# A change to a kernel

A Trainium2 kernel in raw Bass. Each change is traced through the code before it is run; then its result is given, and at the end why.

## The inputs

From the reference program:

~~~python
kernel_name = 'mk_xattn_seq_d1_seqx_r2_51e4e8'
~~~

The reference program's inputs, by name, type and shape:

~~~text
x: float32 [4, 2048, 640]
ctx_768: float32 [4, 154, 384]
L0_xattn_Wq: float32 [640, 640]
L0_xattn_Wk: float32 [384, 640]
L0_xattn_Wv: float32 [384, 640]
L0_xattn_Wq_ca: float32 [4, 640]
L0_xattn_Wk_ca: float32 [384, 640]
L0_xattn_Wv_ca: float32 [384, 640]
L0_xattn_Wout: float32 [640, 640]
L0_xattn_b_out: float32 [640]
~~~

## The kernel

This version passes the check below. Parts that the changes do not touch are left out, as marked.

~~~python
from contextlib import ExitStack
import numpy as np
import concourse.bass as bass
from concourse import mybir
F32 = mybir.dt.float32
F32R = mybir.dt.float32r
ACT = mybir.ActivationFunctionType
ALU = mybir.AluOpType
AX_X = mybir.AxisListType.X
B, S, HID = 4, 2048, 640
HEADS, DH = 8, 80
CAD, TOK, CTX = 384, 4, 154
KEYS = CTX - TOK
SCALE = float(DH) ** -0.5
P = 128
KT = HID // P
CT = CAD // P
CHUNK = 512
CHUNKS = S // CHUNK
ST = CHUNK // P
NST = S // P
VW = DH + 1
REM = KEYS - P
GRP = 4
HT = HEADS * TOK
HALF = HID // 2
BH = B * HT
ROW_OF = np.linspace(0, CAD - 1, S).astype(np.int64)
WIN0 = [int(ROW_OF[CHUNK * i]) for i in range(CHUNKS)]
WIN = max(int(ROW_OF[CHUNK * i + CHUNK - 1]) - WIN0[i] + 1 for i in range(CHUNKS))
TILE_HEADS = [[h for h in range(HEADS) if h * DH < (j + 1) * P and (h + 1) * DH > j * P] for j in range(KT)]
PAIRS = [(j, h) for j in range(KT) for h in TILE_HEADS[j]]
PAIR_AT = {jh: n for n, jh in enumerate(PAIRS)}
BANK_HEADS = [[0, 1, 2], [3, 4, 5], [6, 7]]
def score_runs():
    runs = []
    for bank, heads in enumerate(BANK_HEADS):
        for j in range(KT):
            own = [h for h in TILE_HEADS[j] if h in heads]
            if own:
                runs.append((bank, j, own[0], len(own)))
    return runs
RUNS = score_runs()
SLOTS = S // P
def turns():
    order = [("x", 0, kt) for kt in range(KT)] + [("q", 0, j) for j in range(KT)]
    for s in range(SLOTS):
        c, t = divmod(s, ST)
        ahead = c + 1 < CHUNKS
        if t == ST - 1 and ahead:
            order += [("q", c + 1, j) for j in range(KT)]
        order += [("p", s, part) for part in range(3)]
        if ahead:
            order += [("x", c + 1, kt) for kt in X_EARLY[t] + X_LATE[t]]
            if t == GATHER_AT:
                order.append(("gather", c + 1))
        if s == 0:
            order.append(("gather", 0))
        order += [("o", s, 0), ("o", s, 1)]
    used, copied, use, bank = [0, 0], [0, 0], {}, 1
    for name in order:
        bank = name[2] if name[0] == "o" else 1 - bank
        use[name] = (bank, used[bank], copied[bank])
        used[bank] += 1
        copied[bank] += name[0] != "o"
    return use, used, copied
X_EARLY = [[], [0], [2], []]
X_LATE = [[], [1], [3, 4], []]
GATHER_AT = 1
T_USE, T_USED, T_COPIED = turns()
T_HIGH = {}
for _use in T_USE:
    if _use[0] in "xq":
        T_HIGH[_use] = len(T_HIGH)
T_HIGHS = len(T_HIGH)
START = 1
GX = CHUNKS * KT
RUNG = 16
DIFF = TOK - 1
YW = HEADS * DIFF
SW = YW + 1
GYW = YW + TOK
PHASES, GROUPS = 2, 4
UNITS = CHUNKS * CT * GROUPS
M_BANKS = 3
T_BANK = 2
E_BUFS = 3
E_W = GROUPS * CAD
# ... lines 89 to 106 left out
class Steps:
    def __init__(self, eng, sem, rounds, per_round):
        self.eng, self.sem, self.base, self.per_round, self.n = eng, sem, rounds * per_round, per_round, 0
    def done(self, instruction):
        instruction.then_inc(self.sem, 1)
        self.n += 1
        self.eng.wait_ge(self.sem, self.base + self.n)
    def close(self):
        assert self.n == self.per_round, (self.n, self.per_round)
def cross_attention(nc, x, ctx, Wq, Wk, Wv, Wq_ca, Wk_ca, Wv_ca, Wout, b_out,
                    c_ident, c_head_of, c_block_of, c_pick, c_rem_of, c_last_row, c_hi_lo, c_spread, out):
    with ExitStack() as stack:
        def sb(name, shape, dt=F32):
            return stack.enter_context(nc.sbuf_tensor(name, shape, dt))
        def sem(name):
            return stack.enter_context(nc.semaphore(name))
# ... lines 123 to 128 left out
        vw2_b = sb("vw2_b", [3 * HT + 2, HID], F32R)
        vw2_all = nc.dram_tensor("vw2_all", (3, B * HT, HID), F32, kind="Internal").ap()
        gyw_b = sb("gyw_b", [P, len(PAIRS), GYW])
        gyw_all = nc.dram_tensor("gyw_all", (B, P, len(PAIRS) * GYW), F32, kind="Internal").ap()
        xc = sb("xc", [P, 2 * ST, HID])
        xt_h, xt_l = sb("xt_h", [P, KT, CHUNK], F32R), sb("xt_l", [P, KT, CHUNK], F32R)
        y_all = sb("y_all", [P, NST, HEADS, SW + 7])
        y_flat = y_all[:, :, :, :].rearrange("p s h n -> p (s h n)")
        wk = y_flat[:, 0:CT * HID].rearrange("p (k n) -> p k n", k=CT)
        wv = y_flat[:, CT * HID:2 * CT * HID].rearrange("p (k n) -> p k n", k=CT)
        ca_rows4 = sb("ca_rows4", [TOK, CAD])
        ctx_in = sb("ctx_in", [P, 2, CAD])
        ca_hl = sb("ca_hl", [P, 2, CT, TOK])
        cst = sb("cst", [P, CT, PHASES, P])
        ca_mat = sb("ca_mat", [P, PHASES, CAD], F32R)
# ... lines 144 to 166 left out
        work = sb("work", [P, E_BUFS * E_W])
# ... lines 168 to 179 left out
        xt = work[:, 0:KT * CHUNK].rearrange("p (k s) -> p k s", k=KT)
# ... lines 181 to 199 left out
        ps_t = stack.enter_context(nc.psum_tensor("ps_t", [P, 2, 512], F32))
        ps_s = stack.enter_context(nc.psum_tensor("ps_s", [P, 3, 512], F32))
        ps_w = stack.enter_context(nc.psum_tensor("ps_w", [P, 3, 512], F32))
# ... lines 203 to 214 left out
            sem("kv_in"), sem("enc_full"), sem("enc_ready"), sem("kv_full"), sem("keys_ready"),
            sem("vals_ready"), sem("v_rem_in"))
        keys_high = sem("keys_high")
        y_ones = sem("y_ones")
        xc_in = [sem("xc_in0"), sem("xc_in1")]
        cst_base, ca_base_full, ca_base_ready = sem("cst_base"), sem("ca_base_full"), sem("ca_base_ready")
        gx_turned, xt_copied, gx_used, y_copied, g_split, gt_full, g_ready = (
            sem("gx_turned"), sem("xt_copied"), sem("gx_used"), sem("y_copied"), sem("g_split"), sem("gt_full"),
            sem("g_ready"))
        max_full, max_free, cst_max, ca_full, ca_ready = (
            sem("max_full"), sem("max_free"), sem("cst_max"), sem("ca_full"), sem("ca_ready"))
        sc_full, w_ready, w_used, sums_full, ssum_ready, z_full, z_done = (
            sem("sc_full"), sem("w_ready"), sem("w_used"), sem("sums_full"), sem("ssum_ready"), sem("z_full"),
# ... lines 228 to 231 left out
        t_full, t_free = [sem("t_full0"), sem("t_full1")], [sem("t_free0"), sem("t_free1")]
# ... lines 233 to 239 left out
        SETUP_LOADS = 12
        KV_LOADS = 6
        block = stack.enter_context(nc.Block())
        def bank_of(use):
            return T_USE[use][0]
        def filled(b, use):
            return b * T_USED[T_USE[use][0]] + T_USE[use][1] + 1
        def before(b, use):
            return START + b * T_COPIED[T_USE[use][0]] + T_USE[use][2]
        def copied(b, use):
            return before(b, use) + 1
        gx_banks = [ps_t[:, 0, :], ps_t[:, 1, :]]
# ... lines 252 to 254 left out
        def gy(bank):
            return ps_w[:, bank, 0:2 * HEADS * GYW].rearrange("p (t h n) -> p t h n", t=2, h=HEADS)
        def unit(u):
            phase, v = divmod(u, UNITS)
            q, v = divmod(v, CT * GROUPS)
            ct, r = divmod(v, GROUPS)
            return phase, q, ct, r, ps_s[:, u % M_BANKS, :]
        @block.sync
        def _(sp):
            sp.dma_start(ident[:, :], c_ident).then_inc(su_wq_in, 16)
            sp.dma_start(stage_w, Wq.rearrange("(k p) n -> p k n", p=P)).then_inc(su_wq_in, 16)
            sp.dma_start(wk, Wk_ca.rearrange("(k p) n -> p k n", p=P)).then_inc(su_in, 16)
            sp.dma_start(wv, Wv_ca.rearrange("(k p) n -> p k n", p=P)).then_inc(su_in, 16)
            sp.wait_ge(kv2_ready, 1)
            sp.dma_start(stage_w, Wout.rearrange("(k p) n -> p k n", p=P)).then_inc(su_wout_in, 16)
            sp.wait_ge(gyw_out, 16)
            with sp.Fori(0, B) as b:
                sp.wait_ge(s2_ready, START + b)
                sp.dma_start(gyw_b[:, :, :].rearrange("p n k -> p (n k)"),
                             gyw_all[bass.ds(b, 1)].rearrange("a p n -> p (a n)")).then_inc(kv_in, 16)
                sp.dma_start(wk, Wk.rearrange("(k p) n -> p k n", p=P)).then_inc(kv_in, 16)
                sp.dma_start(wv, Wv.rearrange("(k p) n -> p k n", p=P)).then_inc(kv_in, 16)
                sp.dma_start(ctx_in[:, 0, :], ctx[bass.ds(b, 1), 0:P, :].rearrange("a p n -> p (a n)")).then_inc(kv_in, 16)
                sp.dma_start(ctx_in[0:REM, 1, :],
                             ctx[bass.ds(b, 1), P:KEYS, :].rearrange("a p n -> p (a n)")).then_inc(kv_in, 16)
                sp.dma_start(ca_rows4[:, :],
                             ctx[bass.ds(b, 1), KEYS:CTX, :].rearrange("a p n -> p (a n)")).then_inc(kv_in, 16)
                def load_x(i, k):
                    sp.dma_start(xc[:, k * ST:(k + 1) * ST, :],
                                 x_rows[bass.ds(b * CHUNKS + i, 1)].rearrange("a p t n -> p (a t) n")).then_inc(xc_in[k], 16)
                sp.wait_ge(y_ready, START + b * NST)
                sp.wait_ge(wo_ready, 1)
                load_x(0, 0)
                load_x(1, 1)
                for i in range(2, CHUNKS):
                    sp.wait_ge(gx_turned, b * GX + (i - 1) * KT)
                    load_x(i, i % 2)
                sp.wait_ge(vw2_out, 16 * 3)
                for r in range(3):
                    sp.dma_start(vw2_b[r * HT:(r + 1) * HT, :].bitcast(F32), vw2_all[r, bass.ds(b * HT, HT), :]).then_inc(vw2_in, 16)
                sp.wait_ge(vals_ready, b + 1)
                for q in range(GRP):
                    sp.dma_start(v_rem[q * REM:(q + 1) * REM, :, q, 0:DH],
                                 v_tail[:, :].rearrange("p (r q d) -> p r q d", r=2, q=GRP)[:, :, q, :]).then_inc(v_rem_in, 16)
                for i in range(2):
                    sp.wait_ge(gx_turned, b * GX + (i + 3) * KT)
                    load_x(i, i)
                for c in range(CHUNKS):
                    if c:
                        sp.wait_ge(t_full[bank_of(("gather", c - 1))], filled(b, ("gather", c - 1)))
                    sp.dma_start(pick[:, :], c_pick[c]).then_inc(pick_in, 16)
                    if 1 <= c < CHUNKS - 1:
                        sp.wait_ge(y_ready, START + b * SLOTS + c * ST)
                        load_x(c + 1, (c + 1) % 2)
        @block.tensor
        def _(pe):
            def mm(out, lhs, rhs, start, stop):
                return nc.tensor.matmul(out, lhs, rhs, start=start, stop=stop, skip_group_check=True)
            def mm3(out, lhs_h, lhs_l, rhs_h, rhs_l, start, stop):
                mm(out, lhs_h, rhs_h, start, False)
                mm(out, lhs_h, rhs_l, False, False)
                return mm(out, lhs_l, rhs_h, False, stop)
            def turned(out, in_):
                k = in_.shape[0]
                return nc.tensor.transpose(out, in_, ident[0:k, 0:k])
            pe.wait_ge(su_wq_in, 16 * 2)
            def turn_wq(dst, j):
                for k in range(KT):
                    last = turned(dst[:, k * P:(k + 1) * P], stage_w[:, k, j * P:(j + 1) * P])
                return last
# ... lines 325 to 356 left out
            def turn_x(k, kt, bank, full):
                for t in range(ST):
                    last = turned(bank[:, t * P:(t + 1) * P], xc[:, k * ST + t, kt * P:(kt + 1) * P])
                last.then_inc(full, 1)
            with pe.Fori(0, B) as b:
# ... lines 362 to 383 left out
                def turn_base(a):
                    for c in range(CT):
                        last = turned(ps_w[:, a, c * P:(c + 1) * P], cst[:, c, a, :])
                    last.then_inc(ca_base_full, 1)
                def products(i, kt):
                    pe.wait_ge(xt_copied, b * GX + i * KT + kt + 1)
                    if kt == 0 and i == 0:
                        pe.wait_ge(ca_base_ready, PHASES * (b + 1))
                    if kt == 0 and i:
                        pe.wait_ge(y_copied, (b * CHUNKS + i) * 2)
                    h0, hs, n0 = TILE_HEADS[kt][0], len(TILE_HEADS[kt]), PAIR_AT[(kt, TILE_HEADS[kt][0])]
                    for t in range(ST):
                        at = t % 2 * HEADS * GYW + h0 * GYW
                        last = mm(ps_w[:, t // 2, at:at + hs * GYW], xt[:, kt, t * P:(t + 1) * P],
                                  gyw_b[:, n0:n0 + hs, :].rearrange("p n k -> p (n k)"), kt == 0 and t % 2 == 0, kt == KT - 1)
                    last.then_inc(gx_used, 1)
                def turn_g(i):
                    pe.wait_ge(g_split, (b * CHUNKS + i + 1) * 2)
                    if i:
                        pe.wait_ge(g_ready, b * CHUNKS + i)
                    for t in range(ST):
                        last = turned(ps_w[:, 2, t * P:(t + 1) * P], gst[:, t, :, :].rearrange("p h k -> p (h k)"))
                    last.then_inc(gt_full, 1)
                def max_unit(u):
# ... lines 408 to 411 left out
                        pe.wait_ge(keys_ready, b + 1)
                    if phase == 0 and ct == 0 and r == 0:
                        pe.wait_ge(g_ready, b * CHUNKS + q + 1)
                    if phase and u % M_BANKS == T_BANK and u < UNITS + M_BANKS:
                        pe.wait_ge(ca_ready, b * PHASES + 1)
                    rows = slice(32 * r, 32 * r + RUNG * phase + 3 * TOK)
                    mm(bank, ca_mat[rows, phase, ct * P:(ct + 1) * P], g[rows, q * CHUNK:(q + 1) * CHUNK], True,
                       True).then_inc(max_full, 1)
                def max_units(first, n):
                    for u in range(first, first + n):
                        max_unit(u)
                per_chunk = CT * GROUPS
                for m in range(GX + 1):
                    if m < GX:
                        i, kt = divmod(m, KT)
                        if kt == 0:
                            pe.wait_ge(xc_in[i % 2], 16 * (b * CHUNKS + i // 2 + 1))
                        if m >= 2:
                            pe.wait_ge(xt_copied, b * GX + m - 1)
                        turn_x(i % 2, kt, gx_banks[m % 2], gx_turned)
                    if m == 1:
                        pe.wait_ge(cst_base, b + 1)
                        for a in range(PHASES):
                            turn_base(a)
                    if m >= 1:
                        i, kt = divmod(m - 1, KT)
# ... lines 438 to 446 left out
                def turn_ca(a):
                    pe.wait_ge(cst_max, b * PHASES + a + 1)
                    for c in range(CT):
                        last = turned(ps_s[:, T_BANK, c * P:(c + 1) * P], cst[:, c, a, :])
                    last.then_inc(ca_full, 1)
                def scores(a, st):
                    if st == 0:
                        pe.wait_ge(ca_ready, b * PHASES + a + 1)
                        if a == 0:
                            pe.wait_ge(y_copied, 2 * CHUNKS * (b + 1))
                    for p in range(2):
# ... lines 458 to 463 left out
                        last.then_inc(sc_full, 1)
                def weigh(a, st):
                    n = a * NST + st
                    pe.wait_ge(w_ready, b * PHASES * NST * 2 + n * 2 + 2)
                    if st == 0 and a == 0:
                        pe.wait_ge(y_ones, 2 * (b + 1))
                    if st == 0 and a:
                        pe.wait_ge(ssum_ready, b * PHASES + a)
                    for j in range(GROUPS):
                        last = mm(ps_w[32 * j:32 * (j + 1), 2, 0:CAD], y_all[:, st, 2 * j + a, :], e_buf[n % E_BUFS][:, j, :],
                                  st == 0, st == NST - 1)
                    last.then_inc(w_used, 1)
                def turn_z(a):
                    pe.wait_ge(ssum_ready, b * PHASES + a + 1)
                    for w in range(CHUNKS):
                        last = turned(z_banks[a][:, w * P:(w + 1) * P], ssum[:, WIN0[w]:WIN0[w] + WIN])
                    last.then_inc(z_full, 1)
# ... lines 481 to 492 left out
                        scores(1, st + 1)
                    weigh(1, st)
                    if st == 2:
                        turn_z(0)
                pe.wait_ge(v_rem_in, 16 * GRP * (b + 1))
                tile0, chunk0 = b * SLOTS, b * CHUNKS
                def turn_for_q(c, kts):
                    if 0 in kts:
                        pe.wait_ge(xc_in[c % 2], 16 * (b * CHUNKS + 2 + c // 2 + 1))
                    for kt in kts:
                        use = ("x", c, kt)
                        pe.wait_ge(t_free[bank_of(use)], before(b, use))
                        turn_x(c % 2, kt, ps_t[:, bank_of(use), :], t_full[bank_of(use)])
                def queries(c):
                    if c:
                        pe.wait_ge(ot_low, tile0 + c * ST - 1)
                    for j in range(KT):
                        use = ("q", c, j)
                        if j == 0:
                            pe.wait_ge(t_free[bank_of(use)], before(b, use))
                            pe.wait_ge(t_free[1 - bank_of(use)], before(b, ("q", c, 1)))
                        elif j > 1:
                            pe.wait_ge(t_free[bank_of(use)], before(b, use))
                        cols = slice(j * P, (j + 1) * P)
                        for kt in range(KT):
                            last = mm3(ps_t[:, bank_of(use), :], wq_h[:, kt, cols], wq_l[:, kt, cols], xt_h[:, kt, :],
                                       xt_l[:, kt, :], kt == 0, kt == KT - 1)
                        last.then_inc(t_full[bank_of(use)], 1)
                def gather(c):
                    use = ("gather", c)
                    pe.wait_ge(pick_in, 16 * (chunk0 + c + 1))
                    pe.wait_ge(p2c_ready, chunk0 + c + 1)
                    pe.wait_ge(t_free[bank_of(use)], before(b, use))
                    mm(ps_t[0:3 * HT, bank_of(use), :], p2_chunk[:, :], pick[:, :], True, True).then_inc(t_full[bank_of(use)], 1)
                def tile_scores(s):
                    c, t = divmod(s, ST)
                    if s:
                        pe.wait_ge(p_ready, tile0 + s)
                    seen = None
                    if s == 0:
                        pe.wait_ge(z_done, PHASES * (b + 1))
                    for bank, j, h0, hs in RUNS:
                        if t == 0:
                            pe.wait_ge(t_free[bank_of(("q", c, j))], copied(b, ("q", c, j)))
                        c0 = (h0 - BANK_HEADS[bank][0]) * KEYS
                        at = PAIR_AT[(j, h0)]
                        rows = slice(t * P, (t + 1) * P)
                        last = mm3(ps_s[:, bank, c0:c0 + hs * KEYS], qt_h[:, j, rows], qt_l[:, j, rows],
                                   keys_h[:, at:at + hs, :].rearrange("p h k -> p (h k)"),
                                   keys_l[:, at:at + hs, :].rearrange("p h k -> p (h k)"), bank != seen, True)
                        seen = bank
                    last.then_inc(s_full, 1)
                def turn_weights(s, parts):
                    if parts[0] == 0:
                        if s:
                            pe.wait_ge(ot_low, tile0 + s)
                        pe.wait_ge(p_ready, tile0 + s + 1)
                    else:
                        pe.wait_ge(rem_ready, tile0 + s + 1)
                    for part in parts:
                        use = ("p", s, part)
                        bank = bank_of(use)
                        pe.wait_ge(t_free[bank], before(b, use))
                        if part < 2:
                            for q in range(GRP):
                                last = turned(ps_t[:, bank, q * P:(q + 1) * P], probs[:, GRP * part + q, 0:P])
                        else:
                            for r in range(2):
                                last = turned(ps_t[0:GRP * REM, bank, r * P:(r + 1) * P],
                                              probs_rem[:, GRP * r:GRP * (r + 1), :].rearrange("p q k -> p (q k)"))
                        last.then_inc(t_full[bank], 1)
                def values(s):
                    banks = (2, 0)
                    for r in range(2):
                        use = ("p", s, r)
                        pe.wait_ge(t_free[bank_of(use)], copied(b, use))
                        if r == 1:
                            pe.wait_ge(ya_ready, START + tile0 + s)
                        for q in range(GRP):
                            h = GRP * r + q
                            mm(ps_w[:, banks[r], q * VW:(q + 1) * VW], probs_t[:, h, :], v_main[:, h, :], q == 0, False)
                    use = ("p", s, 2)
                    pe.wait_ge(t_free[bank_of(use)], copied(b, use))
                    for r in range(2):
                        mm(ps_w[:, banks[r], 0:GRP * VW], probs_t[0:GRP * REM, HEADS + r, :],
                           v_rem[:, r, :, :].rearrange("p q v -> p (q v)"), False, True).then_inc(ov_full, 1)
                def turn_o(s):
                    pe.wait_ge(on_ready, tile0 + s + 1)
                    for bank in range(2):
                        pe.wait_ge(t_free[bank], before(b, ("o", s, bank)))
                    for j in range(KT):
                        last = turned(ps_t_flat[:, j * P:(j + 1) * P], o_norm[:, j * P:(j + 1) * P])
                        if j in (3, 4):
                            last.then_inc(t_full[j - 3], 1)
                def project(s, half, kts=range(KT)):
                    c, t = divmod(s, ST)
                    if kts[0]:
                        pass
                    elif half == 0:
                        pe.wait_ge(ot_low, tile0 + s + 1)
                        if t == 0:
                            pe.wait_ge(t_free[bank_of(("gather", c))], copied(b, ("gather", c)))
                    else:
                        pe.wait_ge(y_ready, START + tile0 + s)
                    cols = slice(half * HALF, (half + 1) * HALF)
                    for kt in kts:
                        rows = slice(kt * P, (kt + 1) * P)
                        mm3(ps_w[:, half, 0:HALF], ot_h[:, s % 2, rows], ot_l[:, s % 2, rows], wo_h[:, kt, cols],
                            wo_l[:, kt, cols], kt == 0, False)
                    if kts[-1] == KT - 1:
                        mm(ps_w[:, half, 0:HALF], p2_rows[:, c % 2, t * P:(t + 1) * P], vw2_b[:, cols], False,
                           True).then_inc(y_full, 1)
                turn_for_q(0, range(KT))
                turn_z(1)
                queries(0)
                tile_scores(0)
                pe.wait_ge(vw2_in, 16 * 3 * (b + 1))
                for s in range(SLOTS):
                    c, t = divmod(s, ST)
                    if s + 1 < SLOTS:
                        if t == ST - 1:
                            queries(c + 1)
                        tile_scores(s + 1)
                    turn_weights(s, (0, 1))
                    if s:
                        project(s - 1, 0)
                    turn_weights(s, (2,))
                    if c + 1 < CHUNKS:
                        turn_for_q(c + 1, X_EARLY[t])
                    values(s)
                    if c + 1 < CHUNKS:
                        turn_for_q(c + 1, X_LATE[t])
                        if t == GATHER_AT:
                            gather(c + 1)
                    if s == 0:
                        gather(0)
                    if s:
                        project(s - 1, 1, range(0, 2))
                    turn_o(s)
                    if s:
# ... lines 633 to 636 left out
        def _(act):
# ... lines 638 to 644 left out
            ):
                act.dma_start(dst, src).then_inc(su_in, 16)
            for b in range(B):
                act.dma_start(o_tile[b * TOK:(b + 1) * TOK, 1, 0:CAD], ctx[b, KEYS:CTX, :]).then_inc(su_in, 16)
            act.wait_ge(gyw_ready, 1)
            act.dma_start(gyw_all.rearrange("b p n -> p b n"), gyw_raw.rearrange("p b n k -> p b (n k)")).then_inc(gyw_out, 16)
            act.wait_ge(vw2_ready, 1)
            for r, part in enumerate((vw2_h, vw2_l, vw2_h)):
                act.dma_start(vw2_all[r], part.bitcast(F32)).then_inc(vw2_out, 16)
            with act.Fori(0, B) as b:
                act.wait_ge(enc_full, b + 1)
                nc.scalar.activation(enc_t[:, :, :].rearrange("p c k -> p (c k)"), ps_t[:, 0, 0:CT * KEYS], copy).then_inc(enc_ready, 1)
                act.wait_ge(kv_full, b + 1)
                for half in range(2):
                    nc.scalar.activation(v_main[:, half * GRP:(half + 1) * GRP, 0:DH],
# ... lines 660 to 662 left out
                last.then_inc(vals_ready, 1)
                def copy_x(m):
                    i, kt = divmod(m, KT)
                    act.wait_ge(gx_turned, b * GX + m + 1)
                    if i:
                        act.wait_ge(gx_used, b * GX + m - KT + 1)
                    nc.scalar.activation(xt[:, kt, :], gx_banks[m % 2], copy).then_inc(xt_copied, 1)
                def copy_y(i):
                    for bank in range(2):
                        act.wait_ge(g_split, (b * CHUNKS + i) * 2 + bank + 1)
                        st = i * ST + 2 * bank
                        nc.scalar.activation(y_all[:, st:st + 2, :, 0:YW], gy(bank)[:, :, :, 0:YW], copy).then_inc(y_copied, 1)
                def copy_g(i):
                    act.wait_ge(gt_full, b * CHUNKS + i + 1)
                    nc.scalar.activation(g[:, i * CHUNK:(i + 1) * CHUNK], ps_w[:, 2, :], copy).then_inc(g_ready, 1)
                for m in range(GX):
                    i, kt = divmod(m, KT)
                    copy_x(m)
                    if m == 1:
                        for a in range(PHASES):
                            act.wait_ge(ca_base_full, b * PHASES + a + 1)
                            nc.scalar.activation(ca_mat[:, a, :], ps_w[:, a, 0:CAD], copy).then_inc(ca_base_ready, 1)
                    if i and kt == 0:
                        copy_y(i - 1)
                    if i and kt == 2:
                        copy_g(i - 1)
                copy_y(CHUNKS - 1)
                copy_g(CHUNKS - 1)
                for k in range(2):
                    act.wait_ge(stored[k], START + 16 * b * (SLOTS // 2))
                for a in range(PHASES):
                    for st in range(NST):
                        n = a * NST + st
                        if a and st == 1:
                            act.wait_ge(w_used, (b * PHASES + a) * NST)
                            nc.scalar.activation(ssum[:, :], sums, copy).then_inc(ssum_ready, 1)
                        for p in range(2):
                            act.wait_ge(sc_full, (b * PHASES * NST + n) * 2 + p + 1)
                            if n >= E_BUFS:
                                act.wait_ge(w_used, b * PHASES * NST + n - E_BUFS + 1)
                            nc.scalar.activation(e_buf[n % E_BUFS][:, 2 * p:2 * p + 2, :], score_banks[p], exp,
                                                 scale=SCALE).then_inc(w_ready, 1)
                act.wait_ge(w_used, (b + 1) * PHASES * NST)
                nc.scalar.activation(ssum[:, :], sums, copy).then_inc(ssum_ready, 1)
                tile0 = b * SLOTS
                def high(dst, use):
                    act.wait_ge(t_full[bank_of(use)], filled(b, use))
                    nc.scalar.activation(dst, ps_t[:, bank_of(use), :], copy).then_inc(t_high, 1)
                for kt in range(KT):
                    high(xt_h[:, kt, :], ("x", 0, kt))
                act.wait_ge(s2_ready, START + b + 1)
                nc.scalar.activation(p2[:, :, :], s2[:, :, :], exp, scale=SCALE).then_inc(e2_ready, 1)
                def turned_weights(dst, src, use):
                    act.wait_ge(t_full[bank_of(use)], filled(b, use))
                    nc.scalar.activation(dst, src, copy).then_inc(t_free[bank_of(use)], 1)
                def weights(s):
                    if s:
                        use = ("p", s - 1, 1)
                        act.wait_ge(t_full[bank_of(use)], filled(b, use))
                    act.wait_ge(nmax_ready, tile0 + s + 1)
                    for h in range(HEADS):
                        bank, c = h // 3, h % 3
                        last = nc.scalar.activation(probs[:, h, :], ps_s[:, bank, c * KEYS:(c + 1) * KEYS], exp,
                                                    bias=neg_max[:, s % 2, h:h + 1], scale=SCALE)
                    last.then_inc(p_ready, 1)
                def store(s):
                    act.wait_ge(y_ready, START + tile0 + s + 1)
                    act.dma_start(out_rows[bass.ds(tile0 + s, 1)].rearrange("a p n -> p (a n)"),
                                  o_tile[:, s % 2, :]).then_inc(stored[s % 2], 16)
# ... lines 732 to 734 left out
                for s in range(SLOTS):
# ... lines 736 to 744 left out
                    turned_weights(probs_t[0:GRP * REM, HEADS:HEADS + 2, :],
                                   ps_t[0:GRP * REM, bank_of(use), 0:2 * P].rearrange("p (r s) -> p r s", r=2), use)
                    if s > 1:
                        store(s - 2)
                    if c + 1 < CHUNKS:
                        for kt in X_EARLY[t] + X_LATE[t]:
                            high(xt_h[:, kt, :], ("x", c + 1, kt))
                    for bank in range(2):
                        act.wait_ge(t_full[bank], filled(b, ("o", s, bank)))
                    nc.scalar.activation(ot_h[:, s % 2, :], ps_t_flat[:, 0:HID], copy).then_inc(ot_high, 1)
                store(SLOTS - 2)
                store(SLOTS - 1)
            for k in range(2):
                act.wait_ge(stored[k], START + 16 * B * SLOTS // 2)
        @block.gpsimd
        def _(pool):
            for b in range(B):
                pool.wait_ge(kv_full, b + 1)
                nc.gpsimd.memset(y_all[:, :, :, YW:SW], 1.0).then_inc(y_ones, 1)
                nc.gpsimd.memset(y_all[:, :, :, SW:SW + 7], 0.0).then_inc(y_ones, 1)
        @block.vector
        def _(dve):
# ... lines 767 to 829 left out
            with dve.Fori(0, B) as b:
# ... lines 831 to 843 left out
                def k_psum(j):
                    return ps_s[:, j // 3, j % 3 * KEYS:(j % 3 + 1) * KEYS]
# ... lines 846 to 869 left out
                def unit_maxima(first, n):
                    for u in range(first, first + n):
                        _, q, ct, r, bank = unit(u)
                        dve.wait_ge(max_full, b * PHASES * UNITS + u + 1)
                        n = ct * GROUPS + r
                        v.tensor_reduce(unit_max[:, n, q:q + 1], bank, AX_X, ALU.max).then_inc(max_free, 1)
                maxima = Steps(dve, dve_max, b, 2 * PHASES)
                def place_maxima(a):
                    dve.wait_ge(max_free, b * PHASES * UNITS + (a + 1) * UNITS)
                    maxima.done(v.tensor_reduce(row_max[:, :, :].rearrange("p c r -> p (c r)"), unit_max[:, :, :], AX_X, ALU.max))
                    at = RUNG * a + 3 * TOK
                    high, low = by_rung[:, :, a, :, at], by_rung[:, :, a, :, at + 1]
                    maxima.done(v.tensor_scalar(high.bitcast(F32R), row_max[:, :, :], -1.0, None, ALU.mult))
                    v.scalar_tensor_tensor(low.bitcast(F32R), row_max[:, :, :], -1.0, high, ALU.mult, ALU.subtract).then_inc(cst_max, 1)
                    dve.wait_ge(ca_full, b * PHASES + a + 1)
                    v.tensor_copy(ca_mat[:, a, :], ps_s[:, T_BANK, 0:CAD]).then_inc(ca_ready, 1)
                per_chunk = CT * GROUPS
                for i in range(CHUNKS):
# ... lines 888 to 899 left out
                def head_means(a):
                    dve.wait_ge(z_full, b * PHASES + a + 1)
                    z = z_banks[a].rearrange("p (n k) -> p n k", k=32)
                    zs.done(v.reciprocal(z_rec[:, :], z[:, :, YW]))
                    v.tensor_tensor(z_norm[:, :, :], z[:, :, 0:YW],
                                    z_rec[:, :].unsqueeze(2).broadcast_to([WIN, CHUNKS * GROUPS, YW]), ALU.mult).then_inc(z_done, 1)
                    dve.wait_ge(z_done, b * PHASES + a + 1)
                    zs.done(v.tensor_reduce(s2_diff[:, a, :, :], z_norm[:, :, :].rearrange("p (w j) k -> p w k j", j=GROUPS),
                                            AX_X, ALU.add))
                head_means(0)
                tile0 = b * SLOTS
                def low(dst, high_part, use):
                    dve.wait_ge(t_high, b * T_HIGHS + T_HIGH[use] + 1)
                    v.tensor_tensor(dst, ps_t[:, bank_of(use), :], high_part, ALU.subtract).then_inc(t_free[bank_of(use)], 1)
                for kt in range(KT):
                    low(xt_l[:, kt, :], xt_h[:, kt, :], ("x", 0, kt))
                head_means(1)
                zs.close()
                steps = Steps(dve, dve_p2, b, 6)
                by_head = lambda a: a[:, :, :].rearrange("p w (h t) -> p (w h) t", t=TOK)
                spread_t = s2_max[:, :].unsqueeze(2).broadcast_to([WIN, CHUNKS * HEADS, TOK])
                diffs = s2_diff[:, 0, :, :].rearrange("p w (h t) -> p (w h) t", t=DIFF)
# ... lines 922 to 924 left out
                v.tensor_scalar(by_head(s2)[:, :, 0], s2_max[:, :], -1.0, None, ALU.mult)
                v.tensor_tensor(by_head(s2)[:, :, 1:TOK], diffs, spread_t[:, :, 0:DIFF], ALU.subtract).then_inc(s2_ready, 1)
                dve.wait_ge(e2_ready, b + 1)
                steps.done(v.tensor_reduce(s2_max[:, :], by_head(p2), AX_X, ALU.add))
# ... lines 929 to 936 left out
                def pick_window(c):
                    v.tensor_copy(p2_chunk[:, :], p2_rep[:, c, :, :].rearrange("p r n -> p (r n)")).then_inc(p2c_ready, 1)
                def picked(c):
                    use = ("gather", c)
                    dve.wait_ge(t_full[bank_of(use)], filled(b, use))
                    steps.done(v.tensor_copy(p2_rows[0:3 * HT, c % 2, :], ps_t[0:3 * HT, bank_of(use), :]))
                    low_rows = slice(2 * HT, 3 * HT)
                    v.tensor_tensor(p2_rows[low_rows, c % 2, :], ps_t[low_rows, bank_of(use), :], p2_rows[low_rows, c % 2, :],
                                    ALU.subtract).then_inc(t_free[bank_of(use)], 1)
                def maximum(s):
                    dve.wait_ge(s_full, tile0 + s + 1)
                    v.tensor_reduce(neg_max[:, s % 2, 0:6].rearrange("p (a h) -> p a h", a=2),
                                    ps_s[:, 0:2, 0:3 * KEYS].rearrange("p a (h k) -> p a h k", h=3), AX_X, ALU.max)
                    steps.done(v.tensor_reduce(neg_max[:, s % 2, 6:8], ps_s[:, 2, 0:2 * KEYS].rearrange("p (h k) -> p h k", h=2),
                                               AX_X, ALU.max))
                    v.tensor_scalar(neg_max[:, s % 2, :], neg_max[:, s % 2, :], -SCALE, None, ALU.mult).then_inc(nmax_ready, 1)
                def remaining(s):
                    dve.wait_ge(p_ready, tile0 + s + 1)
                    v.tensor_copy(probs_rem[:, :, :], probs[:, :, P:KEYS]).then_inc(rem_ready, 1)
                def turned_weights(s):
                    use = ("p", s, 1)
                    dve.wait_ge(t_full[bank_of(use)], filled(b, use))
                    v.tensor_copy(probs_t[:, GRP:HEADS, :],
                                  ps_t[:, bank_of(use), :].rearrange("p (r s) -> p r s", r=GRP)).then_inc(t_free[bank_of(use)], 1)
                def normalise(s):
                    for r in range(2):
                        dve.wait_ge(ov_full, (tile0 + s) * 2 + r + 1)
                        o = ps_w[:, 2 if r == 0 else 0, 0:GRP * VW].rearrange("p (q v) -> p q v", q=GRP)
                        steps.done(v.reciprocal(o_rec[:, r * GRP:(r + 1) * GRP], o[:, :, DH]))
                        last = v.tensor_tensor(o_norm[:, r * HALF:(r + 1) * HALF].rearrange("p (q d) -> p q d", q=GRP),
                                               o[:, :, 0:DH],
                                               o_rec[:, r * GRP:(r + 1) * GRP].unsqueeze(2).broadcast_to([P, GRP, DH]), ALU.mult)
                    last.then_inc(on_ready, 1)
                def add_rows(s, half):
                    c, t = divmod(s, ST)
                    if half == 0:
                        dve.wait_ge(stored[s % 2], START + 16 * (b * (SLOTS // 2) + s // 2))
                    dve.wait_ge(y_full, (tile0 + s) * 2 + half + 1)
                    cols = slice(half * HALF, (half + 1) * HALF)
                    v.tensor_tensor(o_tile[:, s % 2, cols], ps_w[:, half, 0:HALF], xc[:, c % 2 * ST + t, cols],
                                    ALU.add).then_inc((ya_ready, y_ready)[half], 1)
                pick_window(0)
                for j in range(KT):
                    low(qt_l[:, j, :], qt_h[:, j, :], ("q", 0, j))
                maximum(0)
                for s in range(SLOTS):
# ... lines 983 to 988 left out
                        maximum(s + 1)
                    turned_weights(s)
                    if s:
                        add_rows(s - 1, 0)
                    if c + 1 < CHUNKS:
                        for kt in X_EARLY[t]:
                            low(xt_l[:, kt, :], xt_h[:, kt, :], ("x", c + 1, kt))
                        if t == GATHER_AT:
                            pick_window(c + 1)
                    normalise(s)
                    if c + 1 < CHUNKS:
                        for kt in X_LATE[t]:
                            low(xt_l[:, kt, :], xt_h[:, kt, :], ("x", c + 1, kt))
                        if t == GATHER_AT:
                            picked(c + 1)
                    if s == 0:
                        picked(0)
                    dve.wait_ge(ot_high, tile0 + s + 1)
                    v.tensor_tensor(ot_l[:, s % 2, :], ps_t_flat[:, 0:HID], ot_h[:, s % 2, :], ALU.subtract).then_inc(ot_low, 1)
                    if s:
                        add_rows(s - 1, 1)
# ... lines 1010 to 1012 left out
_INS = ["x", "ctx_768", "L0_xattn_Wq", "L0_xattn_Wk", "L0_xattn_Wv", "L0_xattn_Wq_ca", "L0_xattn_Wk_ca",
        "L0_xattn_Wv_ca", "L0_xattn_Wout", "L0_xattn_b_out"]
_CONSTS = ["ident", "head_of", "block_of", "pick", "rem_of", "last_row", "hi_lo", "spread"]
def kernel(**inputs):
# ... lines 1017 to 1021 left out
    for name, a in [(n, inputs[n]) for n in _INS] + [(n, consts[n]) for n in _CONSTS]:
        a = np.ascontiguousarray(a)
        arrays[f"in_{name}_dram"] = a
        args.append(nc.dram_tensor(f"in_{name}_dram", a.shape, mybir.dt.from_np(a.dtype), kind="ExternalInput").ap())
    out = nc.dram_tensor("out_dram", (B, S, HID), F32, kind="ExternalOutput").ap()
# ... lines 1027 to 1030 left out
~~~

## The check

Each version is built for the chip and then run in the instruction-level simulator with its race detector on. The run must end, and the outputs must be finite and agree with the reference within bounds. A version can fail by a data race, a semaphore race, a deadlock, NaN or inf, wrong values, a read of memory that it has not written, or a refusal by the build. The simulator fills memory that was never written with NaN and refuses most reads of bytes that still belong to an earlier tile. The race detector takes semaphore waits and drains, with what follows from them, as order. Queue order serves between TensorE's matmuls and transposes, except in the row-tile case below; on another engine it does not order a compute instruction's write after an earlier compute instruction's read, whatever the distance. It also counts as data races, when nothing orders them, two engines on one PSUM bank and 32-partition quadrant, reads included; two matmuls from different row tiles of one tiling mode into one bank and quadrant; and two Pool instructions in which different Q7 cores both read or both write the same 16 partitions, the cores being counted from each operand's start partition. A wait on an engine's compute instruction covers its earlier compute instructions. Most reads of SBUF or PSUM bytes last written under another tensor's name are refused, padding included.

## Change 1, to the kernel above

~~~diff
--- before.py
+++ after.py
@@ -43,7 +43,7 @@
 RUNS = score_runs()
 SLOTS = S // P
 def turns():
-    order = [("x", 0, kt) for kt in range(KT)] + [("q", 0, j) for j in range(KT)]
+    order = [("q", 0, j) for j in range(KT)]
     for s in range(SLOTS):
         c, t = divmod(s, ST)
         ahead = c + 1 < CHUNKS
@@ -51,7 +51,6 @@
             order += [("q", c + 1, j) for j in range(KT)]
         order += [("p", s, part) for part in range(3)]
         if ahead:
-            order += [("x", c + 1, kt) for kt in X_EARLY[t] + X_LATE[t]]
             if t == GATHER_AT:
                 order.append(("gather", c + 1))
         if s == 0:
@@ -70,11 +69,14 @@
 T_USE, T_USED, T_COPIED = turns()
 T_HIGH = {}
 for _use in T_USE:
-    if _use[0] in "xq":
+    if _use[0] == "q":
         T_HIGH[_use] = len(T_HIGH)
 T_HIGHS = len(T_HIGH)
 START = 1
 GX = CHUNKS * KT
+X_ORDER = [1, 2, 3, 0]
+XC_LOADS = [3, 4]
+XC_AT = [2, 3, 3, 4]
 RUNG = 16
 DIFF = TOK - 1
 YW = HEADS * DIFF
@@ -132,6 +134,8 @@
         gyw_all = nc.dram_tensor("gyw_all", (B, P, len(PAIRS) * GYW), F32, kind="Internal").ap()
         xc = sb("xc", [P, 2 * ST, HID])
         xt_h, xt_l = sb("xt_h", [P, KT, CHUNK], F32R), sb("xt_l", [P, KT, CHUNK], F32R)
+        xt_raw = xt_l[:, :, :].bitcast(F32)
+        xt_all = nc.dram_tensor("xt_all", (B * CHUNKS, P, KT * CHUNK), F32, kind="Internal").ap()
         y_all = sb("y_all", [P, NST, HEADS, SW + 7])
         y_flat = y_all[:, :, :, :].rearrange("p s h n -> p (s h n)")
         wk = y_flat[:, 0:CT * HID].rearrange("p (k n) -> p k n", k=CT)
@@ -218,6 +222,8 @@
         y_ones = sem("y_ones")
         xc_in = [sem("xc_in0"), sem("xc_in1")]
         cst_base, ca_base_full, ca_base_ready = sem("cst_base"), sem("ca_base_full"), sem("ca_base_ready")
+        xt_stored = [sem(f"xt_stored{kt}") for kt in range(KT)]
+        xt_in, xt_high, xt_ready = sem("xt_in"), sem("xt_high"), sem("xt_ready")
         gx_turned, xt_copied, gx_used, y_copied, g_split, gt_full, g_ready = (
             sem("gx_turned"), sem("xt_copied"), sem("gx_used"), sem("y_copied"), sem("g_split"), sem("gt_full"),
             sem("g_ready"))
@@ -284,11 +290,25 @@
                                  x_rows[bass.ds(b * CHUNKS + i, 1)].rearrange("a p t n -> p (a t) n")).then_inc(xc_in[k], 16)
                 sp.wait_ge(y_ready, START + b * NST)
                 sp.wait_ge(wo_ready, 1)
-                load_x(0, 0)
-                load_x(1, 1)
-                for i in range(2, CHUNKS):
-                    sp.wait_ge(gx_turned, b * GX + (i - 1) * KT)
-                    load_x(i, i % 2)
+                for i in range(2):
+                    load_x(X_ORDER[i], X_ORDER[i] % 2)
+                for i in range(CHUNKS):
+                    for kt in range(KT):
+                        sp.wait_ge(xt_copied, b * GX + i * KT + kt + 1)
+                        sp.dma_start(xt_all[bass.ds(b * CHUNKS + X_ORDER[i], 1), :, kt * CHUNK:(kt + 1) * CHUNK].rearrange(
+                            "a p n -> p (a n)"), xt[:, kt, :]).then_inc(xt_stored[kt], 16)
+                    if i + 1 < CHUNKS:
+                        sp.wait_ge(gx_turned, b * GX + (i + 1) * KT)
+                        if i + 2 < CHUNKS:
+                            load_x(X_ORDER[i + 2], X_ORDER[i + 2] % 2)
+                        else:
+                            load_x(1, 1)
+                def load_xt(c):
+                    sp.dma_start(xt_raw.rearrange("p k s -> p (k s)"),
+                                 xt_all[bass.ds(b * CHUNKS + c, 1)].rearrange("a p n -> p (a n)")).then_inc(xt_in, 16)
+                for kt in range(KT):
+                    sp.wait_ge(xt_stored[kt], 16 * CHUNKS * (b + 1))
+                load_xt(0)
                 sp.wait_ge(vw2_out, 16 * 3)
                 for r in range(3):
                     sp.dma_start(vw2_b[r * HT:(r + 1) * HT, :].bitcast(F32), vw2_all[r, bass.ds(b * HT, HT), :]).then_inc(vw2_in, 16)
@@ -296,13 +316,14 @@
                 for q in range(GRP):
                     sp.dma_start(v_rem[q * REM:(q + 1) * REM, :, q, 0:DH],
                                  v_tail[:, :].rearrange("p (r q d) -> p r q d", r=2, q=GRP)[:, :, q, :]).then_inc(v_rem_in, 16)
-                for i in range(2):
-                    sp.wait_ge(gx_turned, b * GX + (i + 3) * KT)
-                    load_x(i, i)
                 for c in range(CHUNKS):
                     if c:
                         sp.wait_ge(t_full[bank_of(("gather", c - 1))], filled(b, ("gather", c - 1)))
                     sp.dma_start(pick[:, :], c_pick[c]).then_inc(pick_in, 16)
+                    if c + 1 < CHUNKS:
+                        use = ("q", c, KT - 1)
+                        sp.wait_ge(t_full[bank_of(use)], filled(b, use))
+                        load_xt(c + 1)
                     if 1 <= c < CHUNKS - 1:
                         sp.wait_ge(y_ready, START + b * SLOTS + c * ST)
                         load_x(c + 1, (c + 1) % 2)
@@ -415,7 +436,7 @@
                     if phase and u % M_BANKS == T_BANK and u < UNITS + M_BANKS:
                         pe.wait_ge(ca_ready, b * PHASES + 1)
                     rows = slice(32 * r, 32 * r + RUNG * phase + 3 * TOK)
-                    mm(bank, ca_mat[rows, phase, ct * P:(ct + 1) * P], g[rows, q * CHUNK:(q + 1) * CHUNK], True,
+                    mm(bank, ca_mat[rows, phase, ct * P:(ct + 1) * P], g[rows, X_ORDER[q] * CHUNK:(X_ORDER[q] + 1) * CHUNK], True,
                        True).then_inc(max_full, 1)
                 def max_units(first, n):
                     for u in range(first, first + n):
@@ -425,10 +446,11 @@
                     if m < GX:
                         i, kt = divmod(m, KT)
                         if kt == 0:
-                            pe.wait_ge(xc_in[i % 2], 16 * (b * CHUNKS + i // 2 + 1))
+                            k = X_ORDER[i] % 2
+                            pe.wait_ge(xc_in[k], 16 * (b * XC_LOADS[k] + i // 2 + 1))
                         if m >= 2:
                             pe.wait_ge(xt_copied, b * GX + m - 1)
-                        turn_x(i % 2, kt, gx_banks[m % 2], gx_turned)
+                        turn_x(X_ORDER[i] % 2, kt, gx_banks[m % 2], gx_turned)
                     if m == 1:
                         pe.wait_ge(cst_base, b + 1)
                         for a in range(PHASES):
@@ -496,13 +518,6 @@
                         turn_z(0)
                 pe.wait_ge(v_rem_in, 16 * GRP * (b + 1))
                 tile0, chunk0 = b * SLOTS, b * CHUNKS
-                def turn_for_q(c, kts):
-                    if 0 in kts:
-                        pe.wait_ge(xc_in[c % 2], 16 * (b * CHUNKS + 2 + c // 2 + 1))
-                    for kt in kts:
-                        use = ("x", c, kt)
-                        pe.wait_ge(t_free[bank_of(use)], before(b, use))
-                        turn_x(c % 2, kt, ps_t[:, bank_of(use), :], t_full[bank_of(use)])
                 def queries(c):
                     if c:
                         pe.wait_ge(ot_low, tile0 + c * ST - 1)
@@ -515,6 +530,8 @@
                             pe.wait_ge(t_free[bank_of(use)], before(b, use))
                         cols = slice(j * P, (j + 1) * P)
                         for kt in range(KT):
+                            if j == 0:
+                                pe.wait_ge(xt_ready, (chunk0 + c) * KT + kt + 1)
                             last = mm3(ps_t[:, bank_of(use), :], wq_h[:, kt, cols], wq_l[:, kt, cols], xt_h[:, kt, :],
                                        xt_l[:, kt, :], kt == 0, kt == KT - 1)
                         last.then_inc(t_full[bank_of(use)], 1)
@@ -602,7 +619,6 @@
                     if kts[-1] == KT - 1:
                         mm(ps_w[:, half, 0:HALF], p2_rows[:, c % 2, t * P:(t + 1) * P], vw2_b[:, cols], False,
                            True).then_inc(y_full, 1)
-                turn_for_q(0, range(KT))
                 turn_z(1)
                 queries(0)
                 tile_scores(0)
@@ -617,13 +633,9 @@
                     if s:
                         project(s - 1, 0)
                     turn_weights(s, (2,))
-                    if c + 1 < CHUNKS:
-                        turn_for_q(c + 1, X_EARLY[t])
                     values(s)
-                    if c + 1 < CHUNKS:
-                        turn_for_q(c + 1, X_LATE[t])
-                        if t == GATHER_AT:
-                            gather(c + 1)
+                    if c + 1 < CHUNKS and t == GATHER_AT:
+                        gather(c + 1)
                     if s == 0:
                         gather(0)
                     if s:
@@ -666,15 +678,16 @@
                     act.wait_ge(gx_turned, b * GX + m + 1)
                     if i:
                         act.wait_ge(gx_used, b * GX + m - KT + 1)
+                        act.wait_ge(xt_stored[kt], 16 * (b * CHUNKS + i))
                     nc.scalar.activation(xt[:, kt, :], gx_banks[m % 2], copy).then_inc(xt_copied, 1)
                 def copy_y(i):
                     for bank in range(2):
                         act.wait_ge(g_split, (b * CHUNKS + i) * 2 + bank + 1)
-                        st = i * ST + 2 * bank
+                        st = X_ORDER[i] * ST + 2 * bank
                         nc.scalar.activation(y_all[:, st:st + 2, :, 0:YW], gy(bank)[:, :, :, 0:YW], copy).then_inc(y_copied, 1)
                 def copy_g(i):
                     act.wait_ge(gt_full, b * CHUNKS + i + 1)
-                    nc.scalar.activation(g[:, i * CHUNK:(i + 1) * CHUNK], ps_w[:, 2, :], copy).then_inc(g_ready, 1)
+                    nc.scalar.activation(g[:, X_ORDER[i] * CHUNK:(X_ORDER[i] + 1) * CHUNK], ps_w[:, 2, :], copy).then_inc(g_ready, 1)
                 for m in range(GX):
                     i, kt = divmod(m, KT)
                     copy_x(m)
@@ -708,8 +721,11 @@
                 def high(dst, use):
                     act.wait_ge(t_full[bank_of(use)], filled(b, use))
                     nc.scalar.activation(dst, ps_t[:, bank_of(use), :], copy).then_inc(t_high, 1)
+                def x_high(c, kt):
+                    act.wait_ge(xt_in, 16 * (b * CHUNKS + c + 1))
+                    nc.scalar.activation(xt_h[:, kt, :], xt_raw[:, kt, :], copy).then_inc(xt_high, 1)
                 for kt in range(KT):
-                    high(xt_h[:, kt, :], ("x", 0, kt))
+                    x_high(0, kt)
                 act.wait_ge(s2_ready, START + b + 1)
                 nc.scalar.activation(p2[:, :, :], s2[:, :, :], exp, scale=SCALE).then_inc(e2_ready, 1)
                 def turned_weights(dst, src, use):
@@ -748,7 +764,7 @@
                         store(s - 2)
                     if c + 1 < CHUNKS:
                         for kt in X_EARLY[t] + X_LATE[t]:
-                            high(xt_h[:, kt, :], ("x", c + 1, kt))
+                            x_high(c + 1, kt)
                     for bank in range(2):
                         act.wait_ge(t_full[bank], filled(b, ("o", s, bank)))
                     nc.scalar.activation(ot_h[:, s % 2, :], ps_t_flat[:, 0:HID], copy).then_inc(ot_high, 1)
@@ -911,8 +927,11 @@
                 def low(dst, high_part, use):
                     dve.wait_ge(t_high, b * T_HIGHS + T_HIGH[use] + 1)
                     v.tensor_tensor(dst, ps_t[:, bank_of(use), :], high_part, ALU.subtract).then_inc(t_free[bank_of(use)], 1)
+                def x_low(c, kt):
+                    dve.wait_ge(xt_high, (b * CHUNKS + c) * KT + kt + 1)
+                    v.tensor_tensor(xt_l[:, kt, :], xt_raw[:, kt, :], xt_h[:, kt, :], ALU.subtract).then_inc(xt_ready, 1)
                 for kt in range(KT):
-                    low(xt_l[:, kt, :], xt_h[:, kt, :], ("x", 0, kt))
+                    x_low(0, kt)
                 head_means(1)
                 zs.close()
                 steps = Steps(dve, dve_p2, b, 6)
@@ -971,6 +990,8 @@
                     c, t = divmod(s, ST)
                     if half == 0:
                         dve.wait_ge(stored[s % 2], START + 16 * (b * (SLOTS // 2) + s // 2))
+                        if t == 0:
+                            dve.wait_ge(xc_in[c % 2], 16 * (b * XC_LOADS[c % 2] + XC_AT[c]))
                     dve.wait_ge(y_full, (tile0 + s) * 2 + half + 1)
                     cols = slice(half * HALF, (half + 1) * HALF)
                     v.tensor_tensor(o_tile[:, s % 2, cols], ps_w[:, half, 0:HALF], xc[:, c % 2 * ST + t, cols],
@@ -992,13 +1013,13 @@
                         add_rows(s - 1, 0)
                     if c + 1 < CHUNKS:
                         for kt in X_EARLY[t]:
-                            low(xt_l[:, kt, :], xt_h[:, kt, :], ("x", c + 1, kt))
+                            x_low(c + 1, kt)
                         if t == GATHER_AT:
                             pick_window(c + 1)
                     normalise(s)
                     if c + 1 < CHUNKS:
                         for kt in X_LATE[t]:
-                            low(xt_l[:, kt, :], xt_h[:, kt, :], ("x", c + 1, kt))
+                            x_low(c + 1, kt)
                         if t == GATHER_AT:
                             picked(c + 1)
                     if s == 0:
~~~

### Trace

1. The diff, hunk by hunk.
- `turns()` loses the ("x", …) uses, so the bank numbers and counts of `ps_t`, `t_full` and `t_free` change. `T_HIGH` keeps only q uses. `X_ORDER`, `XC_LOADS` and `XC_AT` are new.
- `xt_raw` is an F32 view of `xt_l`. `xt_all` is new DRAM scratch. The new semaphores are five `xt_stored`, `xt_in`, `xt_high` and `xt_ready`.
- sync: chunks load in order 1,2,3,0. Every `xt[:, kt, :]` is stored to `xt_all`. `load_xt` refills `xt_l`. The old reloads of `xc` are replaced by one `load_x(1, 1)`.
- tensor: `g` columns and `xc` waits follow `X_ORDER`. `turn_for_q` is gone, and `queries` waits on `xt_ready`.
- scalar: `copy_x` waits on `xt_stored` for i > 0. `copy_y` and `copy_g` follow `X_ORDER`. `x_high` replaces `high` for x.
- vector: `x_low` replaces `low` for x, and `add_rows` waits on `xc_in`.

2. Do the `xc` counts agree? Buffer 1 receives chunks 1, 3, 1, 3, which is 4 loads. Buffer 0 receives 2, 0, 2, which is 3. `XC_LOADS = [3, 4]` agrees.
PE trips for b=0: i=0 waits `xc_in[1]` ≥ 16, i=1 waits `xc_in[0]` ≥ 16, i=2 waits `xc_in[1]` ≥ 32 (chunk 3), and i=3 waits `xc_in[0]` ≥ 32 (chunk 0).
`XC_AT`: c=0 needs load 2 of buffer 0, c=1 load 3 of buffer 1, c=2 load 3 of buffer 0, c=3 load 4 of buffer 1. All match.
Overwrites: chunk 3 goes into buffer 1 after `gx_turned` ≥ 5, chunk 0 into buffer 0 after ≥ 10, chunk 1 into buffer 1 after ≥ 15. Chunk 2 waits `y_ready` ≥ START+4 and chunk 3 waits ≥ START+8. Each earlier reader has finished, and no two loads of one buffer are in flight together.

3. Is `xt_all` read only after it is written? Store i of kt waits `xt_copied` ≥ b·20 + 5i + kt + 1. Before `load_xt(0)`, sync waits every `xt_stored[kt]` ≥ 64(b+1), which is the full count of four stores. The Trainium skill's DMA page warns about two in-flight DMAs on one semaphore. Here store i (i > 0) follows an ACT copy that waited for `16 * (b * CHUNKS + i)`, so only one store per semaphore is in flight. The DRAM side is ordered.

4. The life of `xt_l`. `load_xt(0)` in batch b+1 comes after `y_ready` for the whole batch b. `load_xt(c+1)` waits `t_full` for ("q", c, 4), the last matmul group of `queries(c)`, so PE has read all of `xt_h` and `xt_l`. `x_high` waits `xt_in` ≥ 16(4b+c+1). `x_low` waits `xt_high`, reads `xt_raw` and writes `xt_l` element for element in place. PE waits `xt_ready` ≥ 5(4b+c)+kt+1. The kt order 0,1,2,3,4 equals `X_EARLY`+`X_LATE` across tiles, so the counts name the right slices. Both engines may access SBUF, and the F32R output is written as before. `xt_in` never has two loads pending, because q(c) depends on the previous load.

5. Do the bank sequences survive? The first use is q(0,0) on bank 0, then banks alternate. `queries` waits for both banks at j=0, with `before(b, ("q", c, 1))` for the other, and j=1 is covered by that. At q(c+1), `ot_low` ≥ tile0+4(c+1)−1 covers the last o use. The gather order in `turns` (s=1: p, gather(1), o; s=0: p, gather(0), o) matches PE. Every refill of a bank waits for all prior copies, so `t_free` counts remain unambiguous.

6. Can sync block the gather? For c=0 it issues pick 0, then waits q(0,4), done before s=0. For c=1 it waits gather(0) at s=0 and issues pick 1 in time for s=1. It then waits q(1,4) at s=3 and `y_ready` START+4, reached during s=4. Pick 2 is ready for s=5. `load_xt(2)` is issued after s=3 and used at s=5. In the c=2 trip, q(2,4) occurs at s=7, and pick 3 serves s=9. DVE's early `x_low` at s=1 needs ACT after `p` part 2, whose PE transpose needs only earlier DVE work. No cycle appears.

7. `g`: PE reads columns of `X_ORDER[q]` after `g_ready` ≥ 4b+q+1, and the q-th `copy_g` wrote exactly those. `y_all` rows use the same mapping, and `scores(0, 0)` waits for all eight `y_copied`. The maximum over q does not depend on the order.

8. The new reader of `xt`. `xt = work[:, 0:KT * CHUNK]` is fp32 columns 0:2560 of `work`, which has `E_BUFS * E_W` = 4608 columns. The sync stores read it by DMA. What writes those columns next? For i=1..3, ACT's `copy_x` does, after `act.wait_ge(xt_stored[kt], 16 * (b * CHUNKS + i))`; that closes stores 0, 1 and 2.
Store i=3 has no following `copy_x` in the batch. Next come the exps into `e_buf[n % E_BUFS]`, shape [P, 4, 384], three buffers of E_W = 1536 columns. The definition of `e_buf` is left out, but `work` is sized for exactly those three buffers, so buffer 0 lies over xt kt 0..2 and buffer 1 over the rest.

9. Which waits precede the first exp in b=0? On ACT: `gx_turned`, `gx_used`, `xt_stored[kt]` ≥ 48, `g_split`, `gt_full`, `stored[k]` ≥ START, and `sc_full` ≥ 1. For n < 3 there is no `w_used` wait. `xt_stored` ≥ 64 is awaited only by sync. Does its completion come back another way? After that wait sync issues `load_xt(0)`, `vw2_b`, `v_rem` and pick. Their semaphores are `xt_in` (awaited by ACT in `x_high`, after all exps), `vw2_in` and `v_rem_in` (awaited by PE after the weighing), and `pick_in` (later still). `load_x(1, 1)` is issued at i=2, before the i=3 stores, and carries nothing of them. `sc_full` descends from `ca_ready` and `y_copied`, neither of which depends on sync after those stores.
The omitted lines of `scores` predate the new semaphores and cannot wait on them.

10. So for kt=0 the store of chunk 0 (i=3) reads `work[:, 0:512]` while nothing orders ACT's exp write to `e_buf[0]` after it. Before the change the only readers were PE's products, which PE's own progress covered. Part of the max phase lies between in time, but elapsed time is not an order for a detector that takes semaphores. The Trainium skill's DMA page states that completion is known only from the full semaphore count, and issue proves nothing.

11. Space and counts: `xt_raw` adds no bytes, and eight more semaphores look small against the 256 on the core, of which some are reserved. Values would very likely be right, because the store probably ends long before the exps. No deadlock or unwritten read was seen. The forecast is a data race in SBUF between the last chunk's `xt` store and the first exps of the softmax phase. The remaining doubt is the unseen definition of `e_buf`.

Verdict before the run: it fails with a data race (chance of passing: 10 in 100).

### Result

The version failed with a data race.

~~~text
RaceCondition: Single-core race (core 0)
WRITE(work) without proper synchronization with prior op READ(work) that updates xt_stored0 to 64, but this WRITE only waited on xt_stored0 >= 48. The prior op is SDMA packets on HWDGE queue of SP (qSPDynamicHW) engines 0,1,2,3,4,5,6,7,8,9,10,11,12,13,14,15 (#31 on engine 0).
Prior Instruction I-240 :  SP DMACopy wait:S[xt_copied]>=R[SP_tmp_237] out=[dt.float32@xt_all_set:R[SP_tmp_196][[2560, 128], [1, 512]], R64[SP_bcreg1_lo:SP_bcreg1_hi]] in=[dt.float32@work_set:[[4608, 128], [1, 512]], R64[SP_bcreg1_lo:SP_bcreg1_hi]] queue=qSPDynamicHW mode=Copy oob_is_err=True cce_op=AluOpType.bypass single_packet=False ant_dge_precooked=True  update:S[xt_stored0]+=16
Current Instruction I-4080 : ACT Activation wait:S[sc_full]>=R[Activation_tmp_4077] out=[dt.float32@work_set:[[4608, 128], [1, 768]]] in=[dt.float32@ps_t_set:[[1024, 128], [512, 2], [1, 384]], 0, 0.11180339887498948, 0] func=ActivationFunctionType.Exp  update:S[w_ready]++1
~~~

## Trying a fix

Step 10 found it: I-240 is the kt=0 store lifting `xt_stored0` to 64, I-4080 the first exp, held only to 48. ACT must await all five full counts, 16·CHUNKS·(b+1), before any exp, since `xt` spans `work` columns 0:2560, likely reaching into the second exp buffer.

~~~diff
--- before.py
+++ after.py
@@ -704,4 +704,6 @@
                 for k in range(2):
                     act.wait_ge(stored[k], START + 16 * b * (SLOTS // 2))
+                for kt in range(KT):
+                    act.wait_ge(xt_stored[kt], 16 * CHUNKS * (b + 1))
                 for a in range(PHASES):
                     for st in range(NST):
~~~

It should pass. Each `xt_stored[kt]` gets four stores of 16 per batch, so the waits reach 64 in b=0 and every exp follows all reads of `xt`. Within sync's store loop the last stores need only `xt_copied` and `gx_turned`, both reached before any exp, and sync's earlier waits are reached before them, so no cycle arises. The next batch's increments follow ACT's own next copies. A left-out writer of `work` on another engine, or a fault in the reload path hidden so far, remains the risk. Chance of passing: 86 in 100.

The patched version passed the check.

The run confirms that the added waits remove the reported race and that no race, deadlock or wrong value hid behind it; the patched version was not run on a chip. The patch cures the fault. It gives up only the overlap of the first exps with the last stores: the slices kt 3 and 4 could be awaited after the first tile's exps, if the buffers lie as step 8 infers from left-out lines.

## Why change 1 failed

An engine's overwrite of bytes that a DMA reads must be ordered after that DMA's completion, and a wait on its full count serves, the engine's own or one from which a chain of waits leads to the writer; a wait for an earlier count, or one by another queue from which nothing leads to the writer, does not order it. The message applies this rule, and the Trainium skill's DMA page agrees: only the full increment says that a DMA is done.

Before the change only PE's products read `xt`, and ACT's waits followed PE's progress.

On a chip nothing holds the exp back, so exp values could reach `xt_all` if the store were late. Part of the maxima work lies between, so harm is possible but unlikely; not run.

The trace in hindsight. Steps 8 to 10 decided it, and they hold. Step 5's "then banks alternate" is false as a general statement, though harmless: `turns()` puts `("o", s, 0)` on bank 0 whatever came before, so after `("gather", 0)` on bank 0 the same bank follows. Step 9's list of ACT's waits leaves out `gyw_ready`, `vw2_ready`, `enc_full`, `kv_full` and `ca_base_full`, none of which carries the last stores. Step 11's count, "eight more semaphores", is right: five `xt_stored` plus `xt_in`, `xt_high` and `xt_ready`. Step 8 rested on the left-out definition of `e_buf`; the message's output on `work_set` settles that an exp writes `work`. Step 9 leaned on left-out lines of `scores`; the message settles that no wait there carried the last count. The pass of the patched version settles the doubts about counts, banks and deadlock for the simulator.

To carry over. When a change adds a DMA that reads a buffer, find every later compute instruction that writes those bytes, under any view, and check that each is ordered after the last DMA's completion, by semaphore waits or drains, with what follows from them, not only the writer inside the loop.
